# Setup phase of the AdaLN and quantised-FFN kernel: more warm-up matmuls, first-weight rounding and transposes moved earlier, and the copy semaphore for the decoded weight split in two

A Trainium2 kernel in raw Bass, reviewed for correctness before it was run.

## The reference

~~~python
import numpy as np
import jax
import jax.numpy as jnp
def _softmax(x, axis=-1):
    return jax.nn.softmax(x, axis=axis)
def _gelu(x):
    return jax.nn.gelu(x, approximate=True)
def _silu(x):
    return jax.nn.silu(x)
def _sigmoid(x):
    return jax.nn.sigmoid(x)
def _layernorm(x, axis=-1, eps=1e-05):
    m = jnp.mean(x, axis=axis, keepdims=True)
    v = jnp.var(x, axis=axis, keepdims=True)
    return (x - m) / jnp.sqrt(v + eps)
def _scatter_add(tgt, idx, src, axis=0):
    return tgt.at[idx].add(src)
def _segment_sum(src, seg, n):
    return jax.ops.segment_sum(src, seg, n)
kernel_name = 'mk_adaln_ffn_d1_seqx_r4_e36ea9'
def setup_inputs(seed: int=0):
    np.random.seed(seed)
    _w = jnp.asarray
    def _rec_inputs():
        import jax
        import jax.numpy as jnp
        _rk = jax.random.key(seed)
        x = -0.000125 + 0.9999 * jax.random.normal(jax.random.fold_in(_rk, 1), (2, 1024, 256), jnp.float32)
        _lenS = 1024 - jax.random.randint(jax.random.fold_in(_rk, 7), (2,), 0, max(1, 1024 // 4) + 1, jnp.int32)
        _lenS2 = 1024 - jax.random.randint(jax.random.fold_in(_rk, 8), (2,), 0, max(1, 1024 // 4) + 1, jnp.int32)
        cond_512 = 0.00782532 + 1.00527 * jax.random.normal(jax.random.fold_in(_rk, 11), (2, 128), jnp.float32)
        return (x, cond_512)
    x, cond_512 = _rec_inputs()
    def _L0_cond_setup():
        import jax, jax.numpy as jnp
        import numpy as np
        IN_DIM = 256
        OUT_DIM = 256
        MU_DIM = 128
        K = 30
        key = jax.random.key(seed)
        k1, k2, k3, k4, k5 = jax.random.split(key, 5)
        B, S = (16, 512)
        x = jax.random.normal(k1, (B, S, IN_DIM), dtype=jnp.float32)
        mu = jax.random.normal(k2, (B, MU_DIM), dtype=jnp.float32)
        W_dec = jax.random.normal(k3, (MU_DIM, (IN_DIM + 1) * K), dtype=jnp.float32) / np.sqrt(MU_DIM)
        b_dec = jax.random.normal(k4, ((IN_DIM + 1) * K,), dtype=jnp.float32) * 0.01
        V = jax.random.normal(k5, (K, OUT_DIM), dtype=jnp.float32) / np.sqrt(K)
        return {'x': x, 'mu': mu, 'W_dec': W_dec, 'b_dec': b_dec, 'V': V}
    _L0_cond_all = _L0_cond_setup()
    _L0_cond_in = {k: v for k, v in _L0_cond_all.items() if k in ('W_dec', 'b_dec', 'V')}
    del _L0_cond_all
    def _L0_ffn_setup():
        import jax, jax.numpy as jnp
        import numpy as np
        EMBED_DIM = 256
        HIDDEN = 4 * EMBED_DIM
        BATCH, SEQ = (4, 1024)
        EPS = 1e-05
        def _quant_weight(w):
            s = jnp.clip(jnp.mean(jnp.abs(w)), EPS, None)
            wq = jnp.clip(jnp.round(w / s), -1.0, 1.0) * s
            return w + jax.lax.stop_gradient(wq - w)
        def _quant_act(x):
            scale = 127.0 / jnp.clip(jnp.max(jnp.abs(x), axis=-1, keepdims=True), EPS, None)
            xq = jnp.clip(jnp.round(x * scale), -128.0, 127.0) / scale
            return x + jax.lax.stop_gradient(xq - x)
        def _bitlinear(x, w):
            return jnp.einsum('bsi,oi->bso', _quant_act(x), _quant_weight(w))
        key = jax.random.key(seed)
        k1, k2, k3 = jax.random.split(key, 3)
        x = jax.random.normal(k1, (BATCH, SEQ, EMBED_DIM), dtype=jnp.float32)
        w1 = jax.random.normal(k2, (HIDDEN, EMBED_DIM), dtype=jnp.float32) * (1.0 / np.sqrt(EMBED_DIM))
        w2 = jax.random.normal(k3, (EMBED_DIM, HIDDEN), dtype=jnp.float32) * (1.0 / np.sqrt(HIDDEN))
        return {'x': x, 'w1': w1, 'w2': w2}
    _L0_ffn_all = _L0_ffn_setup()
    _L0_ffn_in = {k: v for k, v in _L0_ffn_all.items() if k in ('w1', 'w2')}
    del _L0_ffn_all
    return {'x': x, 'cond_512': cond_512, 'L0_cond_W_dec': _L0_cond_in['W_dec'], 'L0_cond_b_dec': _L0_cond_in['b_dec'], 'L0_cond_V': _L0_cond_in['V'], 'L0_ffn_w1': _L0_ffn_in['w1'], 'L0_ffn_w2': _L0_ffn_in['w2']}
def reference(x, cond_512, L0_cond_W_dec, L0_cond_b_dec, L0_cond_V, L0_ffn_w1, L0_ffn_w2):
    import jax
    import jax.numpy as jnp
    def _L0_cond_ref(x, mu, W_dec, b_dec, V):
        import jax, jax.numpy as jnp
        import numpy as np
        IN_DIM = 256
        OUT_DIM = 256
        MU_DIM = 128
        K = 30
        B = mu.shape[0]
        U = (mu @ W_dec + b_dec).reshape(B, IN_DIM + 1, K)
        param = jnp.einsum('bik,kj->bij', U, V)
        weight = param[:, :-1, :]
        bias = param[:, -1, :]
        out = jnp.einsum('bsd,bde->bse', x, weight)
        out = out + bias[:, None, :]
        return out
    def _L0_ffn_ref(x, w1, w2):
        import jax, jax.numpy as jnp
        import numpy as np
        EMBED_DIM = 256
        HIDDEN = 4 * EMBED_DIM
        BATCH, SEQ = (4, 1024)
        EPS = 1e-05
        def _quant_weight(w):
            s = jnp.clip(jnp.mean(jnp.abs(w)), EPS, None)
            wq = jnp.clip(jnp.round(w / s), -1.0, 1.0) * s
            return w + jax.lax.stop_gradient(wq - w)
        def _quant_act(x):
            scale = 127.0 / jnp.clip(jnp.max(jnp.abs(x), axis=-1, keepdims=True), EPS, None)
            xq = jnp.clip(jnp.round(x * scale), -128.0, 127.0) / scale
            return x + jax.lax.stop_gradient(xq - x)
        def _bitlinear(x, w):
            return jnp.einsum('bsi,oi->bso', _quant_act(x), _quant_weight(w))
        h = jax.nn.gelu(_bitlinear(x, w1), approximate=False)
        return _bitlinear(h, w2)
    x = x + _L0_ffn_ref(_L0_cond_ref(x, cond_512, L0_cond_W_dec, L0_cond_b_dec, L0_cond_V), L0_ffn_w1, L0_ffn_w2)
    return x
_drawn_inputs = setup_inputs
def setup_inputs(seed=0):
    import zlib
    import numpy as np
    out = dict(_drawn_inputs(seed))
    spreads = {}
    factors = {'L0_cond_b_dec': 3.871}
    for name, (base, spread) in spreads.items():
        noise = np.random.default_rng([zlib.crc32(name.encode()), seed]).standard_normal(out[name].shape)
        drawn = base * np.exp(spread * noise) if base else spread * noise
        out[name] = jnp.asarray(drawn.astype(out[name].dtype))
    for name, factor in factors.items():
        out[name] = (out[name] * factor).astype(out[name].dtype)
    return out
~~~

## The kernel before

This version passed the check below.

~~~python
import concourse.bass as bass
from concourse import mybir
from contextlib import ExitStack
FP32 = mybir.dt.float32
BF16 = mybir.dt.bfloat16
I16 = mybir.dt.int16
ALU = mybir.AluOpType
ACT = mybir.ActivationFunctionType
AXX = mybir.AxisListType.X
P = 128
OFFSET = 16384.0
MAGIC = 1.5 * 2 ** 23 + OFFSET
EPS = 1e-5
QMAX = 127.0
def adaln_ffn(nc, x, cond, w_dec, b_dec, v_dec, w1, w2, out):
    B, S, D = x.shape
    MU = cond.shape[1]
    K = v_dec.shape[0]
    H = w1.shape[0]
    TPB = S // P
    NT = B * TPB
    DC = D // P
    HC = H // P
    HALF = H // 2
    assert B == 2 and MU == P and D == 2 * P and H == 8 * P
    FIRST_PAIR, END_PAIR = 1, TPB - 3
    GI = 16
    GN = GI * K
    QUADS = 4
    NQ = D // (GI * QUADS)
    GROUPS = NQ * QUADS
    GPL = 2
    LOADS = GROUPS // GPL
    LOADS_FIRST = 4
    WARM = (8, 2, 2, 2)
    x_v = x.rearrange("b (p t) c -> p b t c", t=TPB)
    out_v = out.rearrange("b (p t) c -> p b t c", t=TPB)
    ctx = ExitStack()
    with ctx:
        def sb(name, shape, dt=FP32):
            return ctx.enter_context(nc.sbuf_tensor(name, shape, dt))
        def pb(name, shape, dt=FP32):
            return ctx.enter_context(nc.psum_tensor(name, shape, dt))
        def sem(name):
            return ctx.enter_context(nc.semaphore(name))
        x_sb = sb("x_sb", [P, B, TPB, D])
        w_dec_sb = sb("w_dec_sb", [P, D * K])
        w_dec_last = sb("w_dec_last", [P, K])
        mu_t = sb("mu_t", [P, B])
        mu_rep = sb("mu_rep", [P, 32 // B, B])
        b_row = sb("b_row", [P, NQ, GN])
        u_row = sb("u_row", [P, NQ, GN])
        warm = sb("warm", [P, 1])
        warm_h = sb("warm_h", [P, 512], BF16)
        b_dec_last = sb("b_dec_last", [K, 1])
        v_sb = sb("v_sb", [K, D])
        w1_sb = sb("w1_sb", [P, HC, D])
        w2_sb = sb("w2_sb", [P, DC, H])
        w1_q = sb("w1_q", [P, HC, D])
        w2_q = sb("w2_q", [P, DC, H])
        ident = sb("ident", [P, P])
        ident_h = sb("ident_h", [P, P], BF16)
        ones = sb("ones", [P, P])
        pick = sb("pick", [P, B, QUADS])
        w1_t = sb("w1_t", [P, DC, H], BF16)
        w2_t = sb("w2_t", [P, HC, D], BF16)
        u_t = sb("u_t", [K, DC, B, P])
        u_last = sb("u_last", [K, B, P])
        w_ada = sb("w_ada", [P, B, DC, D])
        bias_all = sb("bias_all", [P, B, D])
        w1_sum = sb("w1_sum", [P, 2])
        w2_sum = sb("w2_sum", [P, 2])
        w_abs = sb("w_abs", [P, H])
        s1 = sb("s1", [P, 3])
        s2 = sb("s2", [P, 3])
        x_cur = [sb(f"x_cur{k}", [P, D]) for k in range(2)]
        x_t = [sb(f"x_t{k}", [P, DC, P]) for k in range(2)]
        y_sb = [sb(f"y_sb{k}", [P, D]) for k in range(2)]
        y_q = [sb(f"y_q{k}", [P, D]) for k in range(2)]
        yq_t = [sb(f"yq_t{k}", [P, DC, P], BF16) for k in range(2)]
        h_sb = [sb(f"h_sb{k}", [P, H]) for k in range(2)]
        h_q = [sb(f"h_q{k}", [P, H]) for k in range(2)]
        hq_t = [sb(f"hq_t{k}", [P, HC, P], BF16) for k in range(2)]
        o_sb = [sb(f"o_sb{k}", [P, D]) for k in range(2)]
        y_st = [sb(f"y_st{k}", [P, 4]) for k in range(2)]
        h_st = [sb(f"h_st{k}", [P, 4]) for k in range(2)]
        ps_h = [pb(f"ps_h{k}", [P, 2, 512]) for k in range(2)]
        ps_x = pb("ps_x", [P, 512])
        ps_y = pb("ps_y", [P, 512])
        ps_t = pb("ps_t", [P, 512])
        ps_o = pb("ps_o", [P, 512])
        ps_xt = ps_x[:, 0:D].rearrange("p (c q) -> p c q", c=DC)
        ps_yqt = ps_x[:, D:D + D // 2].bitcast(BF16).rearrange("p (c q) -> p c q", c=DC)
        ps_hqt = ps_t[:, :].bitcast(BF16).rearrange("p (c q) -> p c q", c=HC)
        def low_half(t):
            return t.bitcast(BF16).rearrange("p (n two) -> p n two", two=2)[:, :, 0]
        w1_low = low_half(w1_q[:, :, :].rearrange("p t c -> p (t c)")).rearrange("p (t c) -> p t c", t=HC)
        w2_low = low_half(w2_q[:, :, :].rearrange("p a h -> p (a h)")).rearrange("p (a q t) -> p a t q", a=DC, t=HC)
        yq_low = [low_half(y_q[k][:, :]) for k in range(2)]
        hq_low = [low_half(h_q[k][:, :]) for k in range(2)]
        ps_u = [ps_x, ps_y, ps_t, ps_o]
        ps_sum = [ps_h[1][:, 0, 0:1], ps_t[:, 0:1]]
        ps_sel = [bank[0:K, 0:B * P].rearrange("k (b i) -> k b i", b=B) for bank in (ps_x, ps_y)]
        ps_w1t = ps_h[1]
        ps_w2t = [ps_o, ps_t]
        ps_ulast = ps_h[0][0:K, 0, 0:B * P].rearrange("k (b q) -> k b q", b=B)
        ps_bias = ps_h[0][:, 0, :].rearrange("p (b c) -> p b c", b=B)
        ps_w_a0 = ps_h[0][:, 0, :].rearrange("p (b c) -> p b c", b=B)
        ps_w_a1 = [ps_h[0][:, 1, 0:D], ps_h[0][:, 0, 0:D]]
        ps_warm = ps_h[0][:, 1, :]
        s_w1 = [sem(f"w1_loaded{n}") for n in range(2)]
        s_mu = sem("mu_loaded")
        s_brow0 = sem("b_row_zeroed")
        s_brow = sem("b_row_loaded")
        s_small = sem("small_loaded")
        s_wdec = [sem(f"w_dec_loaded{n}") for n in range(LOADS)]
        s_murep = sem("mu_rep_ready")
        s_urow = sem("u_row_copied")
        s_warm = sem("warm_zeroed")
        s_warmh = sem("warm_h_zeroed")
        s_x = [sem(f"x_loaded{n}") for n in range(2)]
        s_w2 = [sem(f"w2_loaded{a}") for a in range(DC)]
        s_ident0 = sem("ident_zeroed")
        s_ident = sem("ident_ready")
        s_identh = sem("ident_bf16_ready")
        s_ones = sem("ones_ready")
        s_wsum = sem("weight_magnitudes_summed")
        s_wtot = sem("weight_magnitudes_totalled")
        s_dve = sem("vector_setup_step")
        s_w1clip = sem("w1_clipped")
        s_s1 = sem("w1_scale_ready")
        s_s2 = sem("w2_scale_ready")
        s_w1q = sem("w1_quantised")
        s_w1t = sem("w1_transposed")
        s_w1c = sem("w1_t_copied")
        s_w2q = sem("w2_quantised")
        s_w2t = sem("w2_transposed")
        s_w2c = sem("w2_t_copied")
        s_u = sem("u_product")
        s_utc = sem("u_t_copied")
        s_sel = sem("u_selected")
        s_wada = sem("w_ada_product")
        s_wadac = sem("w_ada_copied")
        s_w2clip = sem("w2_clipped")
        s_ulast = sem("u_bias_row_product")
        s_ulastc = sem("u_bias_row_ready")
        s_pick0 = sem("pick_zeroed")
        s_pick = sem("pick_ready")
        s_bias = sem("bias_product")
        s_biasc = sem("bias_copied")
        x_cur_ready = sem("x_cur_ready")
        xt_done = sem("xt_done")
        xt_copied = sem("xt_copied")
        y_done = sem("y_done")
        y_sum = sem("y_sum")
        y_max = sem("y_max")
        y_inv = sem("y_inv")
        y_rcp = sem("y_rcp")
        c1_ready = sem("c1_ready")
        yq_ready = sem("yq_ready")
        yqt_done = sem("yqt_done")
        yqt_copied = sem("yqt_copied")
        mm1_done = sem("mm1_done")
        gelu_done = sem("gelu_done")
        h_max = sem("h_max")
        h_inv = sem("h_inv")
        h_rcp = sem("h_rcp")
        c2_ready = sem("c2_ready")
        hq_ready = sem("hq_ready")
        hqt_done = sem("hqt_done")
        hqt_copied = sem("hqt_copied")
        mm2_done = sem("mm2_done")
        out_ready = sem("out_ready")
        store_done = [sem(f"store_done{k}") for k in range(2)]
        def in_loop(j):
            return not isinstance(j, int)
        def live(j):
            return in_loop(j) or 0 <= j < NT
        def x_tile(i, k):
            return x_sb[:, k, i, :] if isinstance(i, int) else x_sb[:, k, bass.ds(i, 1), :].rearrange("p t c -> p (t c)")
        block = ctx.enter_context(nc.Block())
        @block.sync
        def _(sp):
            def load_wdec(n):
                cols = slice(n * GPL * GN, (n + 1) * GPL * GN)
                sp.dma_start(w_dec_sb[:, cols], w_dec[:, cols]).then_inc(s_wdec[n], 16)
            w1_v = w1.rearrange("(p t) c -> p t c", t=HC)
            w2_v = w2.rearrange("(a p) h -> p a h", a=DC)
            with nc.allow_non_contiguous_dma(reason="a few hundred elements"):
                sp.dma_start(mu_t[:, :], cond.rearrange("b m -> m b")).then_inc(s_mu, 16)
                load_wdec(0)
                sp.dma_start(b_dec_last[:, :], b_dec[D * K:].rearrange("(k o) -> k o", o=1)).then_inc(s_small, 16)
                sp.dma_start(w_dec_last[:, :], w_dec[:, D * K:]).then_inc(s_small, 16)
            load_wdec(1)
            sp.dma_start(v_sb[:, :], v_dec).then_inc(s_small, 16)
            sp.wait_ge(s_brow0, 1)
            for b in range(B):
                sp.dma_start(b_row[b:P:32, :, :], b_dec[0:D * K].rearrange("(q g n) -> g q n", g=QUADS, n=GN)).then_inc(s_brow, 16)
            for n in range(2, LOADS_FIRST):
                load_wdec(n)
            for n in range(2):
                half = slice(n * HC // 2, (n + 1) * HC // 2)
                sp.dma_start(w1_sb[:, half, :], w1_v[:, half, :]).then_inc(s_w1[n], 16)
            for n in range(LOADS_FIRST, LOADS):
                load_wdec(n)
            sp.dma_start(x_sb[:, :, 0:2, :], x_v[:, :, 0:2, :]).then_inc(s_x[0], 16)
            for a in range(DC):
                sp.dma_start(w2_sb[:, a, :], w2_v[:, a, :]).then_inc(s_w2[a], 16)
            sp.dma_start(x_sb[:, :, 2:, :], x_v[:, :, 2:, :]).then_inc(s_x[1], 16)
            def store(j, i, k):
                sp.wait_ge(out_ready, j + 1)
                sp.dma_start(out_v[:, k, bass.ds(i, 1), :], o_sb[k][:, :].unsqueeze(1)).then_inc(store_done[k], 16)
            with sp.Fori(0, TPB) as i:
                for k in range(B):
                    store(2 * i + k, i, k)
            for k in range(B):
                sp.wait_ge(store_done[k], 16 * TPB)
        @block.gpsimd
        def _(pool):
            pool.memset(warm_h[:, :], 0.0).then_inc(s_warmh, 1)
            pool.memset(warm[:, :], 0.0).then_inc(s_warm, 1)
            pool.memset(ident[:, :], 0.0).then_inc(s_ident0, 1)
            pool.memset(ones[:, :], 1.0).then_inc(s_ones, 1)
            pool.wait_ge(s_ident0, 1)
            pool.affine_select(out=ident[:, :], in_=ident[:, :], compare_op=ALU.not_equal, fill=1.0, base=0,
                               pattern=[[-1, P]], channel_multiplier=1).then_inc(s_ident, 1)
            pool.wait_ge(s_ident, 1)
            pool.tensor_copy(ident_h[:, :], ident[:, :]).then_inc(s_identh, 1)
            pool.memset(pick[:, :, :], 0.0).then_inc(s_pick0, 1)
            pool.wait_ge(s_pick0, 1)
            pool.affine_select(out=pick[:, :, :], in_=pick[:, :, :], compare_op=ALU.not_equal, fill=1.0,
                               base=0, pattern=[[-1, B], [-32, QUADS]], channel_multiplier=1).then_inc(s_pick, 1)
            def take_x(n, i, k):
                if in_loop(n) or n >= 6:
                    pool.wait_ge(xt_done, n - 1)
                pool.tensor_copy(x_cur[k][:, :], x_tile(i, k)).then_inc(x_cur_ready, 1)
            def scale_y(n, k):
                pool.wait_ge(y_inv, n + 1)
                if in_loop(n) or n >= 2:
                    pool.wait_ge(gelu_done, n - 1)
                pool.tensor_tensor(y_st[k][:, 3:4], y_st[k][:, 1:2], s1[:, 0:1], ALU.mult).then_inc(c1_ready, 1)
            def scale_h(n, k):
                pool.wait_ge(h_inv, n + 1)
                if in_loop(n) or n >= 2:
                    pool.wait_ge(out_ready, n - 1)
                pool.tensor_tensor(h_st[k][:, 3:4], h_st[k][:, 1:2], s2[:, 0:1], ALU.mult).then_inc(c2_ready, 1)
            def slot(j, i, k):
                if live(j - 1):
                    scale_h(j - 1, 1 - k)
                if live(j + 5):
                    take_x(j + 5, i + 2 + k, 1 - k)
                if live(j + 2):
                    scale_y(j + 2, k)
            pool.wait_ge(s_s1, 1)
            scale_y(0, 0)
            scale_y(1, 1)
            pool.wait_ge(s_x[1], 16)
            take_x(4, 2, 0)
            pool.wait_ge(s_s2, 1)
            slot(0, 0, 0)
            slot(1, 0, 1)
            with pool.Fori(FIRST_PAIR, END_PAIR) as i:
                for k in range(2):
                    slot(2 * i + k, i, k)
            for j in range(2 * END_PAIR, NT + 2):
                slot(j, j // 2, j % 2)
        @block.tensor
        def _(pe):
            def transpose_low(dst, src):
                return nc.tensor.transpose(dst, src, ident_h[:, :])
            def transpose_w1():
                for half in range(2):
                    pe.wait_ge(s_w1q, half + 1)
                    for a in range(DC):
                        bank = ps_w1t[:, a, :].bitcast(BF16).rearrange("p (t q) -> p t q", t=HC)
                        for t in range(half * HC // 2, (half + 1) * HC // 2):
                            last = transpose_low(bank[:, t, :], w1_low[:, t, a * P:(a + 1) * P])
                        if half == 1:
                            last.then_inc(s_w1t, 1)
            def transpose_w2():
                pe.wait_ge(s_w2q, 2)
                for r in range(2):
                    bank = ps_w2t[r][:, :].bitcast(BF16).rearrange("p (t a q) -> p t a q", t=HC // 2, a=DC)
                    for t in range(HC // 2):
                        for a in range(DC):
                            last = transpose_low(bank[:, t, a, :], w2_low[:, a, r * (HC // 2) + t, :])
                    last.then_inc(s_w2t, 1)
            def total(part, dst):
                for n in range(2):
                    last = nc.tensor.matmul(dst, ones[:, :], part[:, n:n + 1], start=(n == 0), stop=(n == 1))
                last.then_inc(s_wtot, 1)
            def transpose_x(n, k):
                if not in_loop(n) and n < 4:
                    pe.wait_ge(s_x[0], 16)
                    src = x_tile(n // 2, k)
                else:
                    pe.wait_ge(x_cur_ready, n - 3)
                    src = x_cur[k][:, :]
                if not in_loop(n) and n == 0:
                    pe.wait_ge(s_utc, 1)
                else:
                    pe.wait_ge(xt_copied, n)
                if in_loop(n) or n >= 4:
                    pe.wait_ge(yqt_copied, n - 2)
                for c in range(DC):
                    last = nc.tensor.transpose(ps_xt[:, c, :], src[:, c * P:(c + 1) * P], ident[:, :])
                last.then_inc(xt_done, 1)
            def transpose_yq(n, k):
                pe.wait_ge(yq_ready, n + 1)
                if in_loop(n) or n >= 1:
                    pe.wait_ge(yqt_copied, n)
                for c in range(DC):
                    last = transpose_low(ps_yqt[:, c, :], yq_low[k][:, c * P:(c + 1) * P])
                last.then_inc(yqt_done, 1)
            def product_y(n, k):
                pe.wait_ge(xt_copied, n + 1)
                if not in_loop(n) and n < B:
                    pe.wait_ge(s_wadac, n + 2)
                if in_loop(n) or n >= 1:
                    pe.wait_ge(y_sum, n)
                for c in range(DC):
                    last = nc.tensor.matmul(ps_y[:, 0:D], x_t[k][:, c, :], w_ada[:, k, c, :],
                                            start=(c == 0), stop=(c == DC - 1))
                last.then_inc(y_done, 1)
            def product_1(n, k):
                pe.wait_ge(yqt_copied, n + 1)
                if not in_loop(n) and n == 0:
                    pe.wait_ge(s_w1c, 2)
                if in_loop(n) or n >= 2:
                    pe.wait_ge(gelu_done, n - 1)
                for half in range(2):
                    for c in range(DC):
                        last = nc.tensor.matmul(ps_h[k][:, half, :], yq_t[k][:, c, :],
                                                w1_t[:, c, half * HALF:(half + 1) * HALF],
                                                start=(c == 0), stop=(c == DC - 1))
                last.then_inc(mm1_done, 1)
            def transpose_hq(n, k):
                pe.wait_ge(hq_ready, n + 1)
                if in_loop(n) or n >= 1:
                    pe.wait_ge(hqt_copied, n)
                for t in range(HC):
                    last = transpose_low(ps_hqt[:, t, :], hq_low[k][:, t * P:(t + 1) * P])
                last.then_inc(hqt_done, 1)
            def product_2(n, k):
                pe.wait_ge(hqt_copied, n + 1)
                if in_loop(n) or n >= 1:
                    pe.wait_ge(out_ready, n)
                for t in range(HC):
                    last = nc.tensor.matmul(ps_o[:, 0:D], hq_t[k][:, t, :], w2_t[:, t, :],
                                            start=(t == 0), stop=(t == HC - 1))
                last.then_inc(mm2_done, 1)
            def slot(j, k):
                if live(j):
                    product_1(j, k)
                if live(j + 3):
                    product_y(j + 3, 1 - k)
                if live(j - 1):
                    transpose_hq(j - 1, 1 - k)
                if live(j - 2):
                    product_2(j - 2, k)
                if live(j + 2):
                    transpose_yq(j + 2, k)
                if live(j + 4):
                    transpose_x(j + 4, k)
            def keep_warm(n):
                for _ in range(n):
                    nc.tensor.matmul(ps_warm, warm_h[:, 0:P], warm_h[:, :], start=True, stop=True)
            def product_u(q):
                for g in range(QUADS):
                    n = q * QUADS + g
                    if n % GPL == 0:
                        pe.wait_ge(s_wdec[n // GPL], 16)
                    last = nc.tensor.matmul(ps_u[q][32 * g:32 * g + 32, 0:GN], mu_rep[:, :, :].rearrange("p r b -> p (r b)"),
                                            w_dec_sb[:, n * GN:(n + 1) * GN], start=True, stop=True)
                last.then_inc(s_u, 1)
            def select_u(q):
                a, i0 = q // 2, (q % 2) * (P // 2)
                pe.wait_ge(s_pick, 1)
                pe.wait_ge(s_urow, max(q, a) + 1)
                for i in range(GI):
                    last = nc.tensor.matmul(ps_sel[a][:, :, i0 + i:i0 + P // 2:GI], u_row[:, q, i * K:(i + 1) * K],
                                            pick[:, :, :], start=True, stop=True)
                if q % 2 == 1:
                    last.then_inc(s_sel, 1)
            def product_ulast():
                pe.wait_ge(s_small, 48)
                nc.tensor.matmul(ps_ulast, w_dec_last[:, :], mu_t[:, :].unsqueeze(2).broadcast_to([P, B, P]),
                                 start=True, stop=True).then_inc(s_ulast, 1)
            def decode_bias():
                pe.wait_ge(s_ulastc, 1)
                for b in range(B):
                    last = nc.tensor.matmul(ps_bias[:, b, :], u_last[:, b, :], v_sb[:, :], start=True, stop=True)
                last.then_inc(s_bias, 1)
            def decode(a, b):
                pe.wait_ge(s_utc, a + 1)
                if (a, b) == (0, 0):
                    pe.wait_ge(s_biasc, 1)
                if (a, b) == (1, 1):
                    pe.wait_ge(s_wadac, 1)
                dst = ps_w_a0[:, b, :] if a == 0 else ps_w_a1[b]
                last = nc.tensor.matmul(dst, u_t[:, a, b, :], v_sb[:, :], start=True, stop=True)
                if a == 1 or b == B - 1:
                    last.then_inc(s_wada, 1)
            pe.wait_ge(s_warmh, 1)
            keep_warm(WARM[0])
            pe.wait_ge(s_mu, 16)
            pe.wait_ge(s_murep, 1)
            product_u(0)
            product_ulast()
            keep_warm(WARM[1])
            product_u(1)
            decode_bias()
            select_u(0)
            keep_warm(WARM[2])
            pe.wait_ge(s_ones, 1)
            pe.wait_ge(s_wsum, 2)
            total(w1_sum, ps_sum[0])
            product_u(2)
            select_u(1)
            decode(0, 0)
            decode(0, 1)
            keep_warm(WARM[3])
            product_u(3)
            select_u(2)
            select_u(3)
            transpose_w1()
            decode(1, 0)
            decode(1, 1)
            transpose_x(0, 0)
            transpose_x(1, 1)
            keep_warm(0)
            product_y(0, 0)
            transpose_x(2, 0)
            product_y(1, 1)
            transpose_x(3, 1)
            transpose_yq(0, 0)
            product_y(2, 0)
            transpose_yq(1, 1)
            pe.wait_ge(s_wsum, 4)
            total(w2_sum, ps_sum[1])
            slot(0, 0)
            transpose_w2()
            pe.wait_ge(s_w2c, 2)
            slot(1, 1)
            with pe.Fori(FIRST_PAIR, END_PAIR) as i:
                for k in range(2):
                    slot(2 * i + k, k)
            for j in range(2 * END_PAIR, NT + 2):
                slot(j, j % 2)
        @block.scalar
        def _(act):
            def copy_q(dst, src):
                return nc.scalar.activation(dst, src.bitcast(I16), ACT.Copy, bias=-OFFSET)
            def copy_xt(n, k, bank_written=None):
                act.wait_ge(xt_done, n + 1)
                if in_loop(n) or n >= 2:
                    act.wait_ge(y_done, n - 1)
                nc.scalar.copy(x_t[k][:, :, :], ps_xt).then_inc(xt_copied, 1)
            def copy_yqt(n, k):
                act.wait_ge(yqt_done, n + 1)
                if in_loop(n) or n >= 2:
                    act.wait_ge(mm1_done, n - 1)
                copy_q(yq_t[k][:, :, :], ps_yqt).then_inc(yqt_copied, 1)
            def quantise_y(n, k):
                act.wait_ge(y_rcp, n + 1)
                if in_loop(n) or n >= 2:
                    act.wait_ge(yqt_done, n - 1)
                nc.scalar.activation(y_q[k][:, :], y_sb[k][:, :], ACT.Copy, bias=MAGIC,
                                     scale=y_st[k][:, 2:3]).then_inc(yq_ready, 1)
            def magnitudes(w_half, part):
                nc.scalar.activation(w_abs[:, :], w_half, ACT.Abs, accum_out=part).then_inc(s_wsum, 1)
            def gelu(n, k):
                act.wait_ge(mm1_done, n + 1)
                act.wait_ge(c1_ready, n + 1)
                if in_loop(n) or n >= 2:
                    act.wait_ge(hq_ready, n - 1)
                nc.scalar.activation(h_sb[k][:, :], ps_h[k][:, :, :].rearrange("p a n -> p (a n)"), ACT.Gelu,
                                     scale=y_st[k][:, 3:4]).then_inc(gelu_done, 1)
            def copy_hqt(n, k):
                act.wait_ge(hqt_done, n + 1)
                if in_loop(n) or n >= 2:
                    act.wait_ge(mm2_done, n - 1)
                copy_q(hq_t[k][:, :, :], ps_hqt).then_inc(hqt_copied, 1)
            def slot(j, k):
                if live(j):
                    gelu(j, k)
                if live(j + 2):
                    quantise_y(j + 2, k)
                if live(j - 1):
                    copy_hqt(j - 1, 1 - k)
                if live(j + 4):
                    act.wait_ge(xt_done, j + 5)
                if live(j + 2):
                    copy_yqt(j + 2, k)
                if live(j + 4):
                    copy_xt(j + 4, k)
            act.wait_ge(s_warm, 1)
            nc.scalar.activation(warm[:, :], warm[:, :], ACT.Gelu)
            def copy_w1t(a):
                act.wait_ge(s_w1t, a + 1)
                copy_q(w1_t[:, a, :], ps_w1t[:, a, :].bitcast(BF16)).then_inc(s_w1c, 1)
            def round_w1(n):
                half = slice(n * HC // 2, (n + 1) * HC // 2)
                act.wait_ge(s_w1clip, n + 1)
                act.wait_ge(s_s1, 2)
                nc.scalar.activation(w1_q[:, half, :], w1_q[:, half, :], ACT.Copy, bias=MAGIC,
                                     scale=s1[:, 2:3]).then_inc(s_w1q, 1)
            def round_w2(a):
                act.wait_ge(s_w2clip, a + 1)
                act.wait_ge(s_s2, 2)
                nc.scalar.activation(w2_q[:, a, :], w2_q[:, a, :], ACT.Copy, bias=MAGIC,
                                     scale=s2[:, 2:3]).then_inc(s_w2q, 1)
            def copy_w2t(r):
                act.wait_ge(s_w2t, r + 1)
                copy_q(w2_t[:, r * (HC // 2):(r + 1) * (HC // 2), :], ps_w2t[r][:, :].bitcast(BF16)).then_inc(s_w2c, 1)
            act.wait_ge(s_bias, 1)
            nc.scalar.copy(bias_all[:, :, :], ps_bias).then_inc(s_biasc, 1)
            act.wait_ge(s_w1[1], 16)
            magnitudes(w1_sb[:, HC // 2:, :].rearrange("p t c -> p (t c)"), w1_sum[:, 1:2])
            act.wait_ge(s_sel, 1)
            nc.scalar.copy(u_t[:, 0, :, :], ps_sel[0]).then_inc(s_utc, 1)
            act.wait_ge(s_wada, 1)
            nc.scalar.copy(w_ada[:, :, 0, :], ps_w_a0).then_inc(s_wadac, 1)
            round_w1(0)
            round_w1(1)
            copy_w1t(0)
            copy_w1t(1)
            copy_xt(0, 0)
            copy_xt(1, 1)
            copy_xt(2, 0)
            quantise_y(0, 0)
            act.wait_ge(xt_done, 4)
            act.wait_ge(yqt_done, 1)
            copy_xt(3, 1)
            copy_yqt(0, 0)
            quantise_y(1, 1)
            copy_yqt(1, 1)
            act.wait_ge(s_w2[1], 16)
            magnitudes(w2_sb[:, 1, :], w2_sum[:, 1:2])
            slot(0, 0)
            round_w2(0)
            round_w2(1)
            copy_w2t(0)
            copy_w2t(1)
            slot(1, 1)
            with act.Fori(FIRST_PAIR, END_PAIR) as i:
                for k in range(2):
                    slot(2 * i + k, k)
            for j in range(2 * END_PAIR, NT + 2):
                slot(j, j % 2)
        @block.vector
        def _(dve):
            steps = [0]
            def step(ins):
                steps[0] += 1
                ins.then_inc(s_dve, 1)
                dve.wait_ge(s_dve, steps[0])
            def magnitudes(w_half, part):
                nc.vector.tensor_reduce(part, w_half, AXX, ALU.add, apply_absolute_value=True).then_inc(s_wsum, 1)
            def weight_scales(s, n, ready):
                dve.wait_ge(s_wtot, n)
                step(nc.vector.tensor_scalar(s[:, 0:1], ps_sum[n - 1], 1.0 / (H * D), EPS, ALU.mult, ALU.max))
                nc.vector.tensor_scalar(s[:, 1:2], s[:, 0:1], -1.0, None, ALU.mult).then_inc(ready, 1)
                nc.vector.reciprocal(s[:, 2:3], s[:, 0:1]).then_inc(ready, 1)
            def add_bias(n, k):
                dve.wait_ge(y_done, n + 1)
                if in_loop(n) or n >= 2:
                    dve.wait_ge(yq_ready, n - 1)
                nc.vector.tensor_tensor(y_sb[k][:, :], ps_y[:, 0:D], bias_all[:, k, :], ALU.add).then_inc(y_sum, 1)
            def y_maximum(n, k):
                dve.wait_ge(y_sum, n + 1)
                nc.vector.tensor_reduce(y_st[k][:, 0:1], y_sb[k][:, :], AXX, ALU.max,
                                        apply_absolute_value=True).then_inc(y_max, 1)
            def y_inverse(n, k):
                dve.wait_ge(y_max, n + 1)
                if in_loop(n) or n >= 2:
                    dve.wait_ge(c1_ready, n - 1)
                nc.vector.tensor_scalar(y_st[k][:, 1:2], y_st[k][:, 0:1], EPS, 1.0 / QMAX,
                                        ALU.max, ALU.mult).then_inc(y_inv, 1)
            def y_scale(n, k):
                dve.wait_ge(y_inv, n + 1)
                nc.vector.reciprocal(y_st[k][:, 2:3], y_st[k][:, 1:2]).then_inc(y_rcp, 1)
            def h_maximum(n, k):
                dve.wait_ge(gelu_done, n + 1)
                nc.vector.tensor_reduce(h_st[k][:, 0:1], h_sb[k][:, :], AXX, ALU.max,
                                        apply_absolute_value=True).then_inc(h_max, 1)
            def h_inverse(n, k):
                dve.wait_ge(h_max, n + 1)
                if in_loop(n) or n >= 2:
                    dve.wait_ge(c2_ready, n - 1)
                nc.vector.tensor_scalar(h_st[k][:, 1:2], h_st[k][:, 0:1], EPS, 1.0 / QMAX,
                                        ALU.max, ALU.mult).then_inc(h_inv, 1)
            def h_scale(n, k):
                dve.wait_ge(h_inv, n + 1)
                nc.vector.reciprocal(h_st[k][:, 2:3], h_st[k][:, 1:2]).then_inc(h_rcp, 1)
            def quantise_h(n, k):
                dve.wait_ge(h_rcp, n + 1)
                if in_loop(n) or n >= 2:
                    dve.wait_ge(hqt_done, n - 1)
                nc.vector.tensor_scalar(h_q[k][:, :], h_sb[k][:, :], h_st[k][:, 2:3], MAGIC,
                                        ALU.mult, ALU.add).then_inc(hq_ready, 1)
            def output(n, i, k):
                dve.wait_ge(mm2_done, n + 1)
                dve.wait_ge(c2_ready, n + 1)
                if in_loop(i) or i >= 1:
                    dve.wait_ge(store_done[k], 16 * i)
                nc.vector.scalar_tensor_tensor(o_sb[k][:, :], ps_o[:, 0:D], h_st[k][:, 3:4], x_tile(i, k),
                                               ALU.mult, ALU.add).then_inc(out_ready, 1)
            def slot(j, i, k):
                if live(j):
                    h_maximum(j, k)
                if live(j + 3):
                    add_bias(j + 3, 1 - k)
                if live(j):
                    h_inverse(j, k)
                if live(j + 3):
                    y_maximum(j + 3, 1 - k)
                if live(j):
                    h_scale(j, k)
                if live(j + 3):
                    y_inverse(j + 3, 1 - k)
                if live(j):
                    quantise_h(j, k)
                if live(j + 3):
                    y_scale(j + 3, 1 - k)
                if live(j - 2):
                    output(j - 2, i - 1, k)
            def add_b_dec(q):
                dve.wait_ge(s_u, q + 1)
                nc.vector.tensor_tensor(u_row[:, q, :], ps_u[q][:, 0:GN], b_row[:, q, :], ALU.add).then_inc(s_urow, 1)
            def clip_w1(n):
                half = slice(n * HC // 2, (n + 1) * HC // 2)
                nc.vector.tensor_scalar(w1_q[:, half, :], w1_sb[:, half, :], s1[:, 1:2], s1[:, 0:1],
                                        ALU.max, ALU.min).then_inc(s_w1clip, 1)
            nc.vector.memset(b_row[:, :, :], 0.0).then_inc(s_brow0, 1)
            dve.wait_ge(s_mu, 16)
            nc.vector.tensor_copy(mu_rep[:, :, :], mu_t[:, :].unsqueeze(1).broadcast_to([P, 32 // B, B])).then_inc(s_murep, 1)
            dve.wait_ge(s_ulast, 1)
            nc.vector.tensor_scalar(u_last[:, :, :], ps_ulast, b_dec_last[:, 0:1], None, ALU.add).then_inc(s_ulastc, 1)
            dve.wait_ge(s_brow, 16 * B)
            add_b_dec(0)
            add_b_dec(1)
            dve.wait_ge(s_w1[0], 16)
            magnitudes(w1_sb[:, 0:HC // 2, :].rearrange("p t c -> p (t c)"), w1_sum[:, 0:1])
            weight_scales(s1, 1, s_s1)
            dve.wait_ge(s_s1, 2)
            clip_w1(0)
            clip_w1(1)
            add_b_dec(2)
            add_b_dec(3)
            dve.wait_ge(s_sel, 2)
            nc.vector.tensor_copy(u_t[:, 1, :, :], ps_sel[1]).then_inc(s_utc, 1)
            for b in range(B):
                dve.wait_ge(s_wada, b + 2)
                nc.vector.tensor_copy(w_ada[:, b, 1, :], ps_w_a1[b]).then_inc(s_wadac, 1)
            def first_y(n, k):
                dve.wait_ge(s_biasc, 1)
                add_bias(n, k)
                y_maximum(n, k)
                y_inverse(n, k)
                y_scale(n, k)
            def clip_w2(a):
                nc.vector.tensor_scalar(w2_q[:, a, :], w2_sb[:, a, :], s2[:, 1:2], s2[:, 0:1],
                                        ALU.max, ALU.min).then_inc(s_w2clip, 1)
            first_y(0, 0)
            first_y(1, 1)
            dve.wait_ge(s_w2[0], 16)
            magnitudes(w2_sb[:, 0, :], w2_sum[:, 0:1])
            first_y(2, 0)
            weight_scales(s2, 2, s_s2)
            dve.wait_ge(s_s2, 2)
            clip_w2(0)
            clip_w2(1)
            slot(0, 0, 0)
            slot(1, 0, 1)
            with dve.Fori(FIRST_PAIR, END_PAIR) as i:
                for k in range(2):
                    slot(2 * i + k, i, k)
            for j in range(2 * END_PAIR, NT + 2):
                slot(j, j // 2, j % 2)
_INS = ['x', 'cond_512', 'L0_cond_W_dec', 'L0_cond_b_dec', 'L0_cond_V', 'L0_ffn_w1', 'L0_ffn_w2']
_OUT = (2, 1024, 256)
def kernel(**inputs):
    import numpy as _np
    import concourse.bacc as _bacc
    from concourse import mybir as _mybir
    from concourse.bass_utils import run_bass_kernel_spmd as _run
    nc = _bacc.Bacc("TRN2", target_bir_lowering=False, num_devices=1)
    arrays, args = {}, []
    for name in _INS:
        a = _np.ascontiguousarray(inputs[name])
        arrays[f"in_{name}_dram"] = a
        args.append(nc.dram_tensor(f"in_{name}_dram", a.shape, _mybir.dt.from_np(a.dtype), kind="ExternalInput").ap())
    args.append(nc.dram_tensor("out_dram", _OUT, FP32, kind="ExternalOutput").ap())
    adaln_ffn(nc, *args)
    r = _run(nc, [arrays], core_ids=[0])
    return r.results[0]["out_dram"]
~~~

## The change

The setup before the token loop should keep TensorE busy, so that its clock stays high while it waits for loads and for the other engines. Dummy matmuls are spread over more of the waiting points. ScalarE rounds `w1` as soon as its scale is known, before the copies that belong to the conditioning decode, and TensorE transposes the first half of `w1` while VectorE still prepares the last `u` rows. Since rounding no longer follows the copy of the first half of `w_ada`, the ScalarE and VectorE copies of `w_ada` each get their own semaphore.

~~~diff
--- before.py
+++ after.py
@@ -31,9 +31,9 @@
     GROUPS = NQ * QUADS
     GPL = 2
     LOADS = GROUPS // GPL
     LOADS_FIRST = 4
-    WARM = (8, 2, 2, 2)
+    WARM = (8, 4, 4, 10, 2, 4, 3, 4)
     x_v = x.rearrange("b (p t) c -> p b t c", t=TPB)
     out_v = out.rearrange("b (p t) c -> p b t c", t=TPB)
     ctx = ExitStack()
     with ctx:
@@ -139,9 +139,9 @@
         s_u = sem("u_product")
         s_utc = sem("u_t_copied")
         s_sel = sem("u_selected")
         s_wada = sem("w_ada_product")
-        s_wadac = sem("w_ada_copied")
+        s_wadac = [sem(f"w_ada_copied{a}") for a in range(DC)]
         s_w2clip = sem("w2_clipped")
         s_ulast = sem("u_bias_row_product")
         s_ulastc = sem("u_bias_row_ready")
         s_pick0 = sem("pick_zeroed")
@@ -267,17 +267,16 @@
         @block.tensor
         def _(pe):
             def transpose_low(dst, src):
                 return nc.tensor.transpose(dst, src, ident_h[:, :])
-            def transpose_w1():
-                for half in range(2):
-                    pe.wait_ge(s_w1q, half + 1)
-                    for a in range(DC):
-                        bank = ps_w1t[:, a, :].bitcast(BF16).rearrange("p (t q) -> p t q", t=HC)
-                        for t in range(half * HC // 2, (half + 1) * HC // 2):
-                            last = transpose_low(bank[:, t, :], w1_low[:, t, a * P:(a + 1) * P])
-                        if half == 1:
-                            last.then_inc(s_w1t, 1)
+            def transpose_w1(half):
+                pe.wait_ge(s_w1q, half + 1)
+                for a in range(DC):
+                    bank = ps_w1t[:, a, :].bitcast(BF16).rearrange("p (t q) -> p t q", t=HC)
+                    for t in range(half * HC // 2, (half + 1) * HC // 2):
+                        last = transpose_low(bank[:, t, :], w1_low[:, t, a * P:(a + 1) * P])
+                    if half == 1:
+                        last.then_inc(s_w1t, 1)
             def transpose_w2():
                 pe.wait_ge(s_w2q, 2)
                 for r in range(2):
                     bank = ps_w2t[r][:, :].bitcast(BF16).rearrange("p (t a q) -> p t a q", t=HC // 2, a=DC)
@@ -314,9 +313,10 @@
                 last.then_inc(yqt_done, 1)
             def product_y(n, k):
                 pe.wait_ge(xt_copied, n + 1)
                 if not in_loop(n) and n < B:
-                    pe.wait_ge(s_wadac, n + 2)
+                    pe.wait_ge(s_wadac[0], 1)
+                    pe.wait_ge(s_wadac[1], n + 1)
                 if in_loop(n) or n >= 1:
                     pe.wait_ge(y_sum, n)
                 for c in range(DC):
                     last = nc.tensor.matmul(ps_y[:, 0:D], x_t[k][:, c, :], w_ada[:, k, c, :],
@@ -395,9 +395,9 @@
                 pe.wait_ge(s_utc, a + 1)
                 if (a, b) == (0, 0):
                     pe.wait_ge(s_biasc, 1)
                 if (a, b) == (1, 1):
-                    pe.wait_ge(s_wadac, 1)
+                    pe.wait_ge(s_wadac[0], 1)
                 dst = ps_w_a0[:, b, :] if a == 0 else ps_w_a1[b]
                 last = nc.tensor.matmul(dst, u_t[:, a, b, :], v_sb[:, :], start=True, stop=True)
                 if a == 1 or b == B - 1:
                     last.then_inc(s_wada, 1)
@@ -409,27 +409,31 @@
             product_ulast()
             keep_warm(WARM[1])
             product_u(1)
             decode_bias()
+            keep_warm(WARM[2])
             select_u(0)
-            keep_warm(WARM[2])
+            keep_warm(WARM[3])
             pe.wait_ge(s_ones, 1)
             pe.wait_ge(s_wsum, 2)
             total(w1_sum, ps_sum[0])
+            keep_warm(WARM[4])
             product_u(2)
+            keep_warm(WARM[5])
             select_u(1)
+            keep_warm(WARM[6])
             decode(0, 0)
             decode(0, 1)
-            keep_warm(WARM[3])
+            keep_warm(WARM[7])
             product_u(3)
+            transpose_w1(0)
             select_u(2)
             select_u(3)
-            transpose_w1()
+            transpose_w1(1)
             decode(1, 0)
             decode(1, 1)
             transpose_x(0, 0)
             transpose_x(1, 1)
-            keep_warm(0)
             product_y(0, 0)
             transpose_x(2, 0)
             product_y(1, 1)
             transpose_x(3, 1)
@@ -516,14 +520,14 @@
             act.wait_ge(s_bias, 1)
             nc.scalar.copy(bias_all[:, :, :], ps_bias).then_inc(s_biasc, 1)
             act.wait_ge(s_w1[1], 16)
             magnitudes(w1_sb[:, HC // 2:, :].rearrange("p t c -> p (t c)"), w1_sum[:, 1:2])
+            round_w1(0)
+            round_w1(1)
             act.wait_ge(s_sel, 1)
             nc.scalar.copy(u_t[:, 0, :, :], ps_sel[0]).then_inc(s_utc, 1)
             act.wait_ge(s_wada, 1)
-            nc.scalar.copy(w_ada[:, :, 0, :], ps_w_a0).then_inc(s_wadac, 1)
-            round_w1(0)
-            round_w1(1)
+            nc.scalar.copy(w_ada[:, :, 0, :], ps_w_a0).then_inc(s_wadac[0], 1)
             copy_w1t(0)
             copy_w1t(1)
             copy_xt(0, 0)
             copy_xt(1, 1)
@@ -651,9 +655,9 @@
             dve.wait_ge(s_sel, 2)
             nc.vector.tensor_copy(u_t[:, 1, :, :], ps_sel[1]).then_inc(s_utc, 1)
             for b in range(B):
                 dve.wait_ge(s_wada, b + 2)
-                nc.vector.tensor_copy(w_ada[:, b, 1, :], ps_w_a1[b]).then_inc(s_wadac, 1)
+                nc.vector.tensor_copy(w_ada[:, b, 1, :], ps_w_a1[b]).then_inc(s_wadac[1], 1)
             def first_y(n, k):
                 dve.wait_ge(s_biasc, 1)
                 add_bias(n, k)
                 y_maximum(n, k)
~~~

## The check

The check is the build for the chip, then a run in the instruction-level simulator with its race detector on. The run must end, and the outputs must be finite and agree with the reference within bounds. The ways it can end:

A. it passes
B. a data race: two accesses to the same memory (SBUF, PSUM or DRAM) that nothing orders, a PSUM bank conflict among them
C. a semaphore race: a wait that different increments can meet, or an increment or clear that is not ordered with a wait and can change what the wait sees
D. deadlock or hang: instructions wait on each other for ever, whether the build finds the cycle, the simulator stops, or the run times out
E. NaN or inf turns up in an output or on the way
F. wrong values: finite, but they differ from the reference by more than the check allows
G. a read of memory that was never written or still holds another tile's data, or an access out of bounds
H. the build refuses the kernel: no space, an operand or instruction that the hardware rules do not allow, or a check of the builder such as low-precision accumulation
I. the chip stops the program with an error

## The review, before the run

The main risk is orderings that the old ScalarE sequence gave for free. Before, `transpose_w1` waited on `s_w1q`, and `round_w1` came after the copy of `ps_w_a0`. So everything TensorE did after that transpose followed that copy. This no longer holds, and each dependent has to be rechecked.

**s_wadac.** With one semaphore, VectorE's increment could now overtake ScalarE's. The split closes this. `s_wadac[0]` has one ScalarE increment, and every wait on it is for 1. `s_wadac[1]` has two VectorE increments, and `product_y` waits for `n + 1`, which is 1 and then 2. `decode(1, 1)` waits on `s_wadac[0]`. No use of the old name is left.

**ps_h[0], bank 0.** The sequence is `ps_ulast`, then bias (after `s_ulastc`), then `ps_w_a0` (after `s_biasc`), then `ps_w_a1[1]` (after `s_wadac[0]`), then `product_1(0, 0)`. The last follows `s_wadac[1] >= 2`, waited for in `product_y(1, 1)`. All are ordered.

**ps_h[0], bank 1.** All `keep_warm` writes precede `decode(1, 0)` on the same engine, and nothing else reads the bank before `s_wada` reaches 2. ScalarE may now read bank 0 while `decode(1, 0)` writes bank 1 or VectorE reads it. The Trainium skill's PSUM page confines collisions to one bank and quadrant, so this is safe.

**w_ada (least trusted).** ScalarE writes `w_ada[:, :, 0, :]`, and VectorE may now write `w_ada[:, 0, 1, :]` with no order between them.
- Per partition these are elements 0–255 and 512–767 against 256–511. They interleave but are disjoint.
- A detector that used the enclosing range would object.
- The passing version already had such a pair. `transpose_x(1, 1)` reads `x_sb[:, 1, 0, :]`, elements 2048–2303, after `s_x[0]` only. The second x load writes 512–2047 and 2560–4095 under `s_x[1]`. That pair was accepted.

**ps_h[1].** `total` writes column 0 of bank 0, and VectorE reads it in `weight_scales`. `transpose_w1(0)` overwrites it after `s_w1q >= 1`. That increment follows `s_s1 >= 2`, which follows the `step` that read the sum. `select_u(2)` and `select_u(3)`, now between the two transpose halves, write `ps_y` only. `s_w1t` still rises only in half 1, after both halves of the bank.

**w1_q.** `transpose_w1(0)` reads tiles 0–3 while `round_w1(1)` may write tiles 4–7. These are disjoint, and they could overlap before too.

**ps_x, ps_y, ps_t, ps_o.** `select_u` waits on `s_urow` for 1, 2, 3 and 4, so each `ps_u` bank has been read before reuse. `ps_sel[0]` is copied before `s_utc` reaches 1 and `ps_sel[1]` before it reaches 2. TensorE waits for both before `transpose_x` and `product_y`.

**s_utc** still has increments from two engines. VectorE's needs `s_sel >= 2`, set after `decode(0, 0)` has waited for `s_utc >= 1`, so ScalarE's comes first. `s_wsum` is likewise safe: both w2 increments follow `s_wtot` reaching 1.

**Deadlock.** ScalarE now blocks in `round_w1` before copying `u_t`.
- It needs `s_w1clip` and `s_s1`, hence `total`, hence `s_wsum >= 2`.
- ScalarE adds its share before blocking. VectorE's share needs `s_u >= 2` and the first w1 load.
- TensorE reaches `total` after waits on `s_ulastc`, `s_pick` and `s_urow >= 1` only.
- It then issues `product_u(2)` and `select_u(1)`, and waits for `s_utc` in `decode(0, 0)`.
- ScalarE reaches that copy without needing `transpose_w1`.
- `s_urow` 3 and 4 need `product_u(2)` and `product_u(3)`, both issued before their selects. There is no cycle.

**Other checks.** `WARM` has eight entries and indices 0–7 are used. `warm_h` is zeroed behind `s_warmh`. About 76 semaphores are declared. Arithmetic, dtypes, the token loop and the stores are unchanged.

A 93%, B 3%, C 1.5%, D 1%, E 0.2%, F 0.5%, G 0.3%, H 0.4%, I 0.1%

Forecast: A

## The result

The version passed the check.

## An earlier try

An earlier version of this change failed with a semaphore race:

~~~text
SemaphoreRace: DVE (I-1080) increments semaphore 142:w_ada_copied from 1 to 2 and is not ordered after PE (I-404)'s wait for it >= 1, which can be met by Activation (I-850) (incremented it to 1) and also by this update: on hardware the wait may pass after either.
~~~

From that version to this one:

~~~diff
--- before.py
+++ after.py
@@ -140,7 +140,7 @@
         s_utc = sem("u_t_copied")
         s_sel = sem("u_selected")
         s_wada = sem("w_ada_product")
-        s_wadac = sem("w_ada_copied")
+        s_wadac = [sem(f"w_ada_copied{a}") for a in range(DC)]
         s_w2clip = sem("w2_clipped")
         s_ulast = sem("u_bias_row_product")
         s_ulastc = sem("u_bias_row_ready")
@@ -314,7 +314,8 @@
             def product_y(n, k):
                 pe.wait_ge(xt_copied, n + 1)
                 if not in_loop(n) and n < B:
-                    pe.wait_ge(s_wadac, n + 2)
+                    pe.wait_ge(s_wadac[0], 1)
+                    pe.wait_ge(s_wadac[1], n + 1)
                 if in_loop(n) or n >= 1:
                     pe.wait_ge(y_sum, n)
                 for c in range(DC):
@@ -395,7 +396,7 @@
                 if (a, b) == (0, 0):
                     pe.wait_ge(s_biasc, 1)
                 if (a, b) == (1, 1):
-                    pe.wait_ge(s_wadac, 1)
+                    pe.wait_ge(s_wadac[0], 1)
                 dst = ps_w_a0[:, b, :] if a == 0 else ps_w_a1[b]
                 last = nc.tensor.matmul(dst, u_t[:, a, b, :], v_sb[:, :], start=True, stop=True)
                 if a == 1 or b == B - 1:
@@ -525,7 +526,7 @@
             act.wait_ge(s_sel, 1)
             nc.scalar.copy(u_t[:, 0, :, :], ps_sel[0]).then_inc(s_utc, 1)
             act.wait_ge(s_wada, 1)
-            nc.scalar.copy(w_ada[:, :, 0, :], ps_w_a0).then_inc(s_wadac, 1)
+            nc.scalar.copy(w_ada[:, :, 0, :], ps_w_a0).then_inc(s_wadac[0], 1)
             copy_w1t(0)
             copy_w1t(1)
             copy_xt(0, 0)
@@ -655,7 +656,7 @@
             nc.vector.tensor_copy(u_t[:, 1, :, :], ps_sel[1]).then_inc(s_utc, 1)
             for b in range(B):
                 dve.wait_ge(s_wada, b + 2)
-                nc.vector.tensor_copy(w_ada[:, b, 1, :], ps_w_a1[b]).then_inc(s_wadac, 1)
+                nc.vector.tensor_copy(w_ada[:, b, 1, :], ps_w_a1[b]).then_inc(s_wadac[1], 1)
             def first_y(n, k):
                 dve.wait_ge(s_biasc, 1)
                 add_bias(n, k)
~~~

## Why

The riskiest part is the order that the old ScalarE sequence gave for free. In the version before, the copy of `ps_w_a0` came ahead of `round_w1`, and TensorE's `transpose_w1` waited on `s_w1q` ahead of `decode(1, 0)`. VectorE's copies of `ps_w_a1` wait on `s_wada >= 2` and `>= 3`, which `decode(1, 0)` and `decode(1, 1)` raise. So VectorE's increments of the single `s_wadac` were always ordered after ScalarE's.

Moving `round_w1` ahead of that copy removes the chain. `decode(1, 0)` can now finish while ScalarE has not yet copied `ps_w_a0`. VectorE may then copy `ps_w_a1[0]` and increment first.

The earlier try kept one semaphore in this new order and stopped with "PE (I-404)'s wait for it >= 1, which can be met by Activation (I-850) (incremented it to 1) and also by this update". The only TensorE wait for 1 on `s_wadac` in that version is the one in `decode(1, 1)`. That wait guards real data: `ps_w_a1[1]` is `ps_h[0][:, 0, 0:D]`, the same bytes as `ps_w_a0[:, 0, :]`. If VectorE's increment let it through, the matmul could overwrite what ScalarE had still to copy. In the tool's run ScalarE had come first, so the report is about missing order. Wrong values from it are not run.

The two versions differ only in the semaphore, so the split decides the outcome:
- `s_wadac[0]` has one increment, from ScalarE, and each wait on it is for 1.
- `s_wadac[1]` has two, both from VectorE in program order. `pe.wait_ge(s_wadac[1], n + 1)` waits for 1 at `product_y(0, 0)` and for 2 at `product_y(1, 1)`, the order in which `b` is copied.
- Had the old `n + 2` been left on `s_wadac[1]`, `product_y(1, 1)` would wait for 3 of 2 increments for ever (not run).

The ScalarE write and the first VectorE write of `w_ada` now have no order between them. Per partition, ScalarE writes elements 0–255 and 512–767, while VectorE writes 256–511 and then 768–1023. They share no byte, and the pass shows that the detector accepts the interleaving. The second VectorE write is ordered anyway, because it needs `decode(1, 1)`.

Reuse of `ps_h[0]` bank 0 is closed by `s_ulastc`, `s_biasc`, `s_wadac[0]` and lastly `s_wadac[1] >= 2`, which `product_y(1, 1)` waits for before `product_1(0, 0)`. The warm-up matmuls rise from 14 to 39 but all write `ps_h[0][:, 1, :]`. They precede `decode(1, 0)`, the first matmul whose result in that bank is read.

Splitting `transpose_w1` does no harm because its two banks, `ps_h[1]`, are not touched by the selects in between, which write `ps_y`. The sum in it was read before `s_s1`, hence before `s_w1q`. `s_w1t` rises only in half 1.

For deadlock, ScalarE adds its share to `s_wsum` before blocking in `round_w1`. TensorE's `total` precedes `decode(0, 0)`, which waits for the later `u_t` copy. Had `copy_w1t(0)` been moved ahead of that copy too, it would wait for `transpose_w1(1)`, which stands after `decode(0, 0)`, and `decode(0, 0)` would wait for the copy behind `copy_w1t(0)`. That is a cycle (not run).

The evidence isolates only the semaphore split. The other places rest on the code and on the single pass.

## On a chip

A simulator pass does not show whether the 39 warm-up matmuls keep the array at its full clock: the Trainium skill's TensorE page describes an activity window of about 3.4 µs that runs free of the kernel's start, and no timing is shown here. Reading bank 0 of `ps_h[0]` while TensorE writes bank 1 rests on the code's bank layout and on the skill's rule that collisions are per bank and quadrant; no chip run of this kernel is shown.

## The review in hindsight

The forecast was right. The deciding step was to ask what had followed from the old ScalarE order, and then: "With one semaphore, VectorE's increment could now overtake ScalarE's. The split closes this." That is the fault of the earlier try, and the counts of one increment against waits for 1, and two against waits for 1 and 2, closed it. It follows from the moved `round_w1` lines, the wait on `s_w1q` in `transpose_w1` and the changed declaration, and the text of the change points to it.

The doubt about `w_ada` was settled with element ranges and an unordered pair in the version that had already passed, and the run agreed.

There is one real but small flaw. The deadlock check says TensorE reaches `total` after waits on three semaphores "only". It also waits on `s_warmh`, `s_mu`, `s_murep`, `s_small`, `s_ones` and the `w_dec` loads. None of these depends on the reordered ScalarE code, so the conclusion stands.

## What to carry to other kernels

When work is moved on one engine, list what the old position ordered without saying so, above all increments from two engines to one semaphore. If a wait for a low count can now be met by either engine, give each engine its own semaphore and recount every wait against the new totals. Check which bytes the ambiguous wait guards, since a reused PSUM region may be overwritten before it is read. In the earlier try the race detector reported the missing order although the run itself had taken the intended one.
